# A change to a kernel

A Trainium2 kernel in raw Bass. Each change is traced through the code before it is run; then its result is given, and at the end why.

## The inputs

From the reference program:

~~~python
kernel_name = 'mk_dlrm_tower_d1_rec_r8_602d09'
~~~

The reference program's inputs, by name, type and shape:

~~~text
dense_ctx: float32 [512, 16]
ids: int32 [512, 27]
tbl_0: float32 [125000, 128]
tbl_1: float32 [1000, 128]
tbl_2: float32 [12500, 128]
tbl_3: float32 [12500, 128]
tbl_4: float32 [1250, 128]
tbl_5: float32 [12500, 128]
tbl_6: float32 [12500, 128]
tbl_7: float32 [12500, 128]
tbl_8: float32 [1250, 128]
tbl_9: float32 [12500, 128]
tbl_10: float32 [12500, 128]
tbl_11: float32 [12500, 128]
tbl_12: float32 [1000, 128]
tbl_13: float32 [1000, 128]
tbl_14: float32 [1250, 128]
tbl_15: float32 [1000, 128]
tbl_16: float32 [12500, 128]
tbl_17: float32 [1000, 128]
tbl_18: float32 [1250, 128]
tbl_19: float32 [1000, 128]
tbl_20: float32 [1000, 128]
tbl_21: float32 [1000, 128]
tbl_22: float32 [1000, 128]
tbl_23: float32 [1000, 128]
tbl_24: float32 [1000, 128]
tbl_25: float32 [1000, 128]
tbl_26: float32 [1000, 128]
W_top1: float32 [367, 512]
b_top1: float32 [512]
W_top2: float32 [512, 256]
b_top2: float32 [256]
W_top3: float32 [256, 1]
~~~

## The kernel

This version passes the check below. Lines that stand in the diff are not repeated here, as marked.

~~~python
from contextlib import ExitStack
import numpy as np
import concourse.bass as bass
from concourse import mybir
P = 128
# ... lines 6 to 82 stand in the diff
        def sem(name):
# ... lines 84 to 184 stand in the diff
            sp.wait_ge(stored, 16)
        @block.gpsimd
        def _(pool):
# ... lines 188 to 200 stand in the diff
        @block.tensor
# ... lines 202 to 319 stand in the diff
                    layer2(*x)
                else:
# ... lines 322 to 518 stand in the diff
    for name in arrays:
# ... lines 520 to 526 stand in the diff
~~~

## The check

Each version is built for the chip and then run in the instruction-level simulator with its race detector on. The run must end, and the outputs must be finite and agree with the reference within bounds. A version can fail by a data race, a semaphore race, a deadlock, NaN or inf, wrong values, a read of memory that it has not written, or a refusal by the build. The simulator fills memory that was never written with NaN and refuses most reads of bytes that still belong to an earlier tile.

## Change 1, to the kernel above

~~~diff
--- before.py
+++ after.py
@@ -6,77 +6,48 @@
 T = 4
 B = T * P
 F = 27
-PAIRED = 24
-SLOTS = 32
+RING = F - 1
+HALF = RING // 2
+COLS = HALF + 1
 DENSE = 16
 H1, H2 = 512, 256
-HOT = 9
-WHOLE = 8
-FIRST = 1
+N1, N2 = H1 // P, H2 // P
+KT = 4
+LAST_K = 96
+HOT = 11
 CH = 8
-HR = 125
-BATCH = 2
-RING = 5
+PAIR = 2
+ONEHOTS = 6
+RAWS = 3
+SPLITS = 4
+PER = 4
+GB = 16
 WARM = 4
-RAWS = 4
-SPLITS = 2 * BATCH
-PER = 4
-WG = [[8, 8, 8, 8]] * (T - 1) + [[8, 12, 12]]
-TURNS = 2
-PITCH = 128
-KT = 3
-EXTRA = 2
-N1, N2 = H1 // P, H2 // P
 V = [125000, 1000, 12500, 12500, 1250, 12500, 12500, 12500, 1250, 12500, 12500, 12500, 1000,
      1000, 1250, 1000, 12500, 1000, 1250, 1000, 1000, 1000, 1000, 1000, 1000, 1000, 1000]
-HOT_F = [f for f in range(F) if V[f] == CH * HR][:HOT]
+ROWS = 1000
+HOT_F = [f for f in range(F) if V[f] == ROWS][:HOT]
 GAT_F = [f for f in range(F) if f not in HOT_F]
-SINGLE = F - PAIRED
-ORDER = GAT_F + HOT_F[WHOLE:] + HOT_F[SINGLE:WHOLE] + HOT_F[:SINGLE]
-NG = [len(GAT_F) + (HOT - WHOLE if t < FIRST else 0) for t in range(T)]
-GG = [[list(range(a, min(a + PER, n))) for a in range(0, n, PER)] for n in NG]
-BATCHES = [(list(range(a, min(a + BATCH, WHOLE))), 0, B) for a in range(0, WHOLE, BATCH)] + [
-    ([k], FIRST * P, B) for k in range(WHOLE, HOT)]
+ORDER = GAT_F + HOT_F
+NG = len(GAT_F)
+GG = [list(range(a, min(a + PER, NG))) for a in range(0, NG, PER)]
+PAIRS = [list(range(a, min(a + PAIR, HOT))) for a in range(0, HOT, PAIR)]
 F32 = mybir.dt.float32
 F32R = mybir.dt.float32r
 I32 = mybir.dt.int32
+I16 = mybir.dt.int16
 U32 = mybir.dt.uint32
 ALU = mybir.AluOpType
 ACT = mybir.ActivationFunctionType
-def parts(k):
-    return [(0, CH // 2), (CH // 2, CH)] if k < BATCH else [(0, CH)]
-def pieces(k, c):
-    if k < BATCH:
-        return (c // (CH // 2)) * BATCH + k + 1
-    return BATCH + k + 1
-def loads(b):
-    new = [k for k in BATCHES[b][0] if all(k not in x[0] for x in BATCHES[:b])]
-    return [(k,) + parts(k)[i] for i in range(len(parts(new[0]) if new else [])) for k in new]
-def onehot_place(b, c):
-    serial, n = [], 0
-    for x in range(b + 1):
-        share = 1 if x < WHOLE // BATCH else 2
-        serial += [n + y // share for y in range(CH)]
-        n = serial[-1] + 1
-    v = serial[CH * b + c]
-    before = [i for i, w in enumerate(serial) if w == v - RING]
-    share = 1 if b < WHOLE // BATCH else 2
-    return v % RING, (c % share) * B, before[-1] + 1 if before else 0
-def outputs(t):
-    last = max(b for b, (_, s0, s1) in enumerate(BATCHES) if s0 <= t * P < s1)
-    return sum(len(x[0]) for x in BATCHES[:last + 1])
 STEPS = """
-    hot 0 0, hot 0 1, turn 0 0, hot 1 0, turn 0 1, dense, hot 1 1, turn 0 2, hot 2 0, turn 0 3,
-    hot 2 1, turn 0 4, turn 1 0, hot 3 0, turn 1 1, hot 3 1, turn 1 2, hot 4 0,
-    dots 0 0, turn 1 3, dots 0 1, hot 4 1, dots 0 2, turn 1 4, dots 0 3, turn 2 0,
-    dots 1 0, turn 2 1, dots 1 1, l1 0,
-    dots 1 2, turn 2 2, dots 1 3, turn 2 3, turn 2 4, l2 0, dots 2 0, l3 0, dots 2 1,
-    turn 3 0, l1 1, dots 2 2, dots 2 3, turn 3 1, turn 3 2, l2 1,
-    l1 2, turn 3 3, turn 3 4, l3 1, dots 3 0, dots 3 1, dots 3 2, l2 2, l1 3, l3 2, l2 3, l3 3"""
+    hot 0 0, hot 0 1, turn 0 0, hot 1 0, hot 1 1, turn 0 1, hot 2 0, turn 0 2, hot 2 1, turn 0 3,
+    hot 3 0, turn 1 0, hot 3 1, turn 1 1, hot 4 0, hot 4 1, turn 1 2, hot 5 0, hot 5 1,
+    dots 0 0, dots 0 1, turn 1 3, l1 0, dots 1 0, dots 1 1, l2 0, l3 0, turn 2 0, l1 1, turn 2 1, l2 1, l3 1,
+    turn 2 2, turn 2 3, dots 2 0, dots 2 1, turn 3 0, l1 2, turn 3 1, l2 2, l3 2, turn 3 2, turn 3 3,
+    dots 3 0, dots 3 1, l1 3, l2 3, l3 3"""
 STEPS = [(x.split()[0], *map(int, x.split()[1:])) for x in STEPS.split(",")]
-def build(nc, ids, ids_hot, dense, tables, w1, w1_dense, b1, w2, b2, w3, consts, take_c, out):
-    turns = [x[1:] for x in STEPS if x[0] == "turn"]
-    dots = [x[1:] for x in STEPS if x[0] == "dots"]
+TURNS = [x[1:] for x in STEPS if x[0] == "turn"]
+def build(nc, ids, ids_hot, hot_rows, tables, dense, w1, w2, wb, consts, take_c, out):
     with ExitStack() as ctx:
         def sb(name, shape, dt=F32):
             return ctx.enter_context(nc.sbuf_tensor(name, shape, dt))
@@ -84,101 +55,70 @@
             return ctx.enter_context(nc.semaphore(name))
         ids_sb = sb("ids_sb", [P, T * F], I32)
         csb = sb("csb", [P, P + CH])
-        mask = sb("mask", [P, KT + EXTRA], I32)
+        mask = sb("mask", [P, HALF], I32)
         warm = sb("warm", [P, 512])
-        idsb = sb("idsb", [P, 2, BATCH * B], I32)
-        raw = sb("raw", [P, RAWS, CH, P])
-        hi = sb("hi", [P, SPLITS, CH, P], F32R)
-        lo = sb("lo", [P, SPLITS, CH, P], F32R)
-        onehot = sb("onehot", [P, RING, BATCH * B], F32R)
-        E = sb("E", [P, 2, max(NG), P])
-        eT = sb("eT", [P, B, SLOTS])
-        G = sb("G", [P, T, KT, P])
+        idsb = sb("idsb", [P, HOT, B], I16)
+        raw = sb("raw", [P, RAWS, CH * P])
+        hi = sb("hi", [P, SPLITS, CH * P], F32R)
+        lo = sb("lo", [P, SPLITS, CH * P], F32R)
+        onehot = sb("onehot", [P, ONEHOTS, PAIR * B], F32R)
+        E = sb("E", [P, T, NG, P])
+        eT = sb("eT", [P, B, F])
+        G = sb("G", [P, KT, B])
         w1_sb = sb("w1_sb", [P, KT, H1])
-        w1d = sb("w1d", [P, H1])
-        w1d_parts = sb("w1d_parts", [P, H1], F32R)
-        dense_parts = sb("dense_parts", [P, T, P], F32R)
         w2_sb = sb("w2_sb", [P, N1, H2])
-        wb = sb("wb", [P, N1 + 2 * N2])
-        dn = sb("dn", [P, T, DENSE])
-        dn4 = sb("dn4", [P, T, 4, 32])
-        h1 = sb("h1", [P, 2, N1, P])
-        h2 = sb("h2", [P, 2, N2, P])
+        wb_sb = sb("wb_sb", [P, 2 * N2])
+        h1 = sb("h1", [P, 2, H1])
+        h2 = sb("h2", [P, 2, H2])
         y = sb("y", [P, T])
         ident = csb[:, 0:P]
         ps = ctx.enter_context(nc.psum_tensor("ps", [P, 8, 512], F32))
-        TURN, MLP = 4, 6
+        TURN, DOTS, L1, L2 = 2, 4, 0, 1
         ids_in, const_in, dense_in, w_in = sem("ids_in"), sem("const_in"), sem("dense_in"), sem("w_in")
-        w1d_in = sem("w1d_in")
-        idsb_in = [sem(f"idsb_in{b}") for b in range(len(BATCHES))]
-        piece_in = [sem(f"piece_in{i}") for i in range(sum(len(loads(b)) for b in range(len(BATCHES))))]
-        gathered = {(t, g): sem(f"gathered{t}_{g}") for t in range(T) for g in range(len(GG[t]))}
-        warm_set = sem("warm_set")
+        idsb_in = [sem(f"idsb_in{b}") for b in range(len(PAIRS))]
+        raw_in = [sem(f"raw_in{k}") for k in range(HOT)]
+        gathered = {(t, g): sem(f"gathered{t}_{g}") for t in range(T) for g in range(len(GG))}
+        warm_set, G_zero = sem("warm_set"), sem("G_zero")
         hi_done, lo_done = sem("hi_done"), sem("lo_done")
-        onehot_done, onehot_used, hot_out = sem("onehot_done"), sem("onehot_used"), sem("hot_out")
+        onehot_done, onehot_used = sem("onehot_done"), sem("onehot_used")
+        hot_done, hot_out = sem("hot_done"), sem("hot_out")
         turn_done, turn_out = sem("turn_done"), sem("turn_out")
-        last_turn_out = sem("last_turn_out")
-        dn4_zero, dense_set, dense_turned = sem("dn4_zero"), sem("dense_set"), sem("dense_turned")
-        dense_hi, dense_lo, w1d_hi, w1d_lo = sem("dense_hi"), sem("dense_lo"), sem("w1d_hi"), sem("w1d_lo")
-        dots_done, base_out = sem("dots_done"), sem("base_out")
-        over_done, dots_out = sem("over_done"), sem("dots_out")
-        l1_done, l1_out_s, l1_out_v = sem("l1_done"), sem("l1_out_s"), sem("l1_out_v")
-        l2_done, l2_out_s, l2_out_v = sem("l2_done"), sem("l2_out_s"), sem("l2_out_v")
+        dots_done, base_out, dots_out = sem("dots_done"), sem("base_out"), sem("dots_out")
+        l1_done, l1_out = sem("l1_done"), sem("l1_out")
+        l2_done, l2_out = sem("l2_done"), sem("l2_out")
         l3_done, l3_out, stored = sem("l3_done"), sem("l3_out"), sem("stored")
         block = ctx.enter_context(nc.Block())
-        def window_bank(t, w):
-            return (3 if t == T - 1 else 2) * (w % 2)
-        def own(i, s, first, k, step=4):
-            t, w = dots[i]
-            bank = window_bank(t, w)
-            ng, g0 = WG[t][w], sum(WG[t][:w])
-            src = ps[32 * s:32 * s + 32, bank:bank + ng // 4, :].rearrange("p k c -> p (k c)")
-            src = src[:, 0:ng * PITCH].rearrange("p (g c) -> p g c", c=PITCH)
-            a = s * F + first
-            src = src[:, :, a:a + step * (k - 1) + 1:step].rearrange("p g k -> p k g")
-            return src, slice(4 * g0 + s, 4 * (g0 + ng), 4), ng
         def hot_bank(b, j):
-            return MLP + 1 if b == len(BATCHES) - 1 else (BATCH * b + j) % 4
-        def l1_bank(t, n):
-            return {T - 2: 2, T - 1: 3}.get(t, MLP) + n // 2
-        def l2_bank(t, n):
-            return (0 if t == T - 1 else MLP) + n
-        def l3_bank(t):
-            return 5 if t == T - 1 else MLP
+            return 4 * (b % 2) + j
+        def dots_bank(t):
+            return DOTS + 2 * (t % 2)
+        def spread(t, s, first, n):
+            b0 = dots_bank(t)
+            src = ps[32 * s:32 * s + F, b0:b0 + 2, 0:GB * F].rearrange("p b (g j) -> p j b g", j=F)
+            return src[:, first:first + 4 * (n - 1) + 1:4, :, :]
+        def place(t, s, m, n):
+            c0 = t * P + 32 * s
+            return G[32 * m:32 * m + F, 0:n, c0:c0 + 32].rearrange("p k (b g) -> p k b g", b=2)
         @block.sync
         def _(sp):
             sp.dma_start(ids_sb[:, :], ids).then_inc(ids_in, 16)
-            i = 0
-            for b, (ks, s0, s1) in enumerate(BATCHES):
-                def ids_of_batch():
-                    if b >= 2:
-                        sp.wait_ge(onehot_done, CH * (b - 1))
-                    a0, a1 = ks[0] * B + s0, ks[-1] * B + s1
-                    sp.dma_start(idsb[0:HR, b % 2, 0:a1 - a0],
-                                 ids_hot[:, a0:a1].to_broadcast([HR, a1 - a0])).then_inc(idsb_in[b], 16)
-                if b == 1:
-                    ids_of_batch()
-                for k, c0, c1 in loads(b):
+            sp.dma_start(raw[:, 0, :], hot_rows[:, 0, :]).then_inc(raw_in[0], 16)
+            sp.dma_start(idsb[:, 0:PAIR, :], ids_hot[:, 0:PAIR, :].to_broadcast([P, PAIR, B])).then_inc(idsb_in[0], 16)
+            sp.dma_start(raw[:, 1, :], hot_rows[:, 1, :]).then_inc(raw_in[1], 16)
+            for b in range(1, len(PAIRS)):
+                k0, k1 = PAIRS[b][0], PAIRS[b][-1] + 1
+                sp.dma_start(idsb[:, k0:k1, :],
+                             ids_hot[:, k0:k1, :].to_broadcast([P, k1 - k0, B])).then_inc(idsb_in[b], 16)
+                for k in PAIRS[b]:
                     if k >= RAWS:
-                        sp.wait_ge(lo_done, pieces(k - RAWS, CH - 1))
-                    sp.dma_start(raw[0:HR, k % RAWS, c0:c1, :],
-                                 tables[HOT_F[k]].rearrange("(p c) d -> p c d", c=CH)[:, c0:c1, :]
-                                 ).then_inc(piece_in[i], 16)
-                    i += 1
-                    if i == 1:
-                        ids_of_batch()
-                        sp.dma_start(csb[:, :], consts).then_inc(const_in, 16)
-                if b == 1:
-                    sp.dma_start(dn[:, :, :], dense.rearrange("(p t) f -> p t f", t=T)).then_inc(dense_in, 16)
-                if b >= 2:
-                    ids_of_batch()
+                        sp.wait_ge(lo_done, k - RAWS + 1)
+                    sp.dma_start(raw[:, k % RAWS, :], hot_rows[:, k, :]).then_inc(raw_in[k], 16)
                 if b == 2:
+                    sp.wait_ge(G_zero, 1)
+                    sp.dma_start(G[64:64 + DENSE + 1, KT - 1, :], dense).then_inc(dense_in, 16)
                     sp.dma_start(w1_sb[:, :, :], w1).then_inc(w_in, 16)
-                    sp.dma_start(w1d[:, :], w1_dense).then_inc(w1d_in, 16)
                     sp.dma_start(w2_sb[:, :, :], w2.rearrange("(k p) n -> p k n", p=P)).then_inc(w_in, 16)
-                    sp.dma_start(wb[:, 0:N1], b1).then_inc(w_in, 16)
-                    sp.dma_start(wb[:, N1:N1 + N2], b2).then_inc(w_in, 16)
-                    sp.dma_start(wb[:, N1 + N2:], w3).then_inc(w_in, 16)
+                    sp.dma_start(wb_sb[:, :], wb).then_inc(w_in, 16)
                     sp.dma_start(mask[:, :], take_c).then_inc(w_in, 16)
             sp.wait_ge(l3_out, T)
             sp.dma_start(out.rearrange("(p t) f -> p (t f)", t=T), y[:, :]).then_inc(stored, 16)
@@ -188,13 +128,11 @@
             pool.memset(warm[:, :], 0.0).then_inc(warm_set, 1)
             pool.wait_ge(ids_in, 16)
             for t in range(T):
-                for g, slots in enumerate(GG[t]):
-                    if t >= 2:
-                        pool.wait_ge(turn_done, turns.index((t - 2, g)) + 1)
+                for g, slots in enumerate(GG):
                     for slot in slots:
                         f = ORDER[slot]
                         pool.indirect_dma_start(
-                            out=E[:, t % 2, slot, :], out_offset=None, in_=tables[f],
+                            out=E[:, t, slot, :], out_offset=None, in_=tables[f],
                             in_offset=bass.IndirectOffsetOnAxis(
                                 ap=ids_sb[:, t * F + f:t * F + f + 1].bitcast(U32), axis=0),
                         ).then_inc(gathered[t, g], 16)
@@ -202,118 +140,81 @@
         def _(pe):
             def hot(b, half):
                 if half == 0 and b >= 2:
-                    pe.wait_ge(hot_out, BATCH * (b - 1))
+                    pe.wait_ge(hot_out, PAIR * (b - 1))
                 for c in range(half * CH // 2, (half + 1) * CH // 2):
                     u = CH * b + c
                     pe.wait_ge(onehot_done, u + 1)
-                    ks, s0, s1 = BATCHES[b]
-                    buffer, col, _ = onehot_place(b, c)
-                    for j, k in enumerate(ks):
-                        if c % (CH // 2) == 0:
-                            pe.wait_ge(hi_done, pieces(k, c))
-                            pe.wait_ge(lo_done, pieces(k, c))
-                        cols = onehot[0:HR, buffer, col + j * (s1 - s0):col + (j + 1) * (s1 - s0)]
-                        acc = ps[:, hot_bank(b, j), 0:s1 - s0]
-                        pe.matmul(acc, hi[0:HR, k % SPLITS, c, :], cols,
-                                  start=(c == 0), stop=False)
-                        mm = pe.matmul(acc, lo[0:HR, k % SPLITS, c, :], cols,
-                                       start=False, stop=(c == CH - 1))
+                    for j, k in enumerate(PAIRS[b]):
+                        if c == 0:
+                            pe.wait_ge(lo_done, k + 1)
+                        rows = slice(c * P, (c + 1) * P)
+                        cols = onehot[:, u % ONEHOTS, j * B:(j + 1) * B]
+                        acc = ps[:, hot_bank(b, j), :]
+                        pe.matmul(acc, hi[:, k % SPLITS, rows], cols, start=(c == 0), stop=False)
+                        mm = pe.matmul(acc, lo[:, k % SPLITS, rows], cols, start=False, stop=(c == CH - 1))
                     mm.then_inc(onehot_used, 1)
-            def turn_dense():
-                pe.wait_ge(dense_set, 1)
-                for t in range(T):
-                    mm = pe.transpose(ps[:, MLP, t * P:(t + 1) * P],
-                                      dn4[:, t, :, :].rearrange("p q f -> p (q f)"), ident)
-                mm.then_inc(dense_turned, 1)
             def turn(t, g):
-                i = turns.index((t, g))
-                pe.wait_ge(gathered[t, g], 16 * len(GG[t][g]))
-                if i >= TURNS:
-                    pe.wait_ge(turn_out, i - TURNS + 1)
-                for q, slot in enumerate(GG[t][g]):
-                    mm = pe.transpose(ps[:, TURN + i % TURNS, q * P:(q + 1) * P],
-                                      E[:, t % 2, slot, :], ident)
+                i = TURNS.index((t, g))
+                pe.wait_ge(gathered[t, g], 16 * len(GG[g]))
+                if i >= 2:
+                    pe.wait_ge(turn_out, i - 1)
+                for q, slot in enumerate(GG[g]):
+                    mm = pe.transpose(ps[:, TURN + i % 2, q * P:(q + 1) * P], E[:, t, slot, :], ident)
                 mm.then_inc(turn_done, 1)
-            def window(t, w):
-                i = dots.index((t, w))
-                if w == 0:
-                    if t == T - 1:
-                        pe.wait_ge(turn_out, len(turns) - 1)
-                        pe.wait_ge(last_turn_out, 1)
-                    else:
-                        pe.wait_ge(turn_out, turns.index((t, len(GG[t]) - 1)) + 1)
-                    if t in (0, FIRST):
-                        pe.wait_ge(hot_out, outputs(t))
-                if i >= 2:
-                    pe.wait_ge(dots_out, i if (t, w) == (T - 1, 0) else i - 1)
-                if (t, w) == (T - 1, 1):
-                    pe.wait_ge(l1_out_s, N1 * t)
-                for g in range(WG[t][w]):
-                    c0 = t * P + 4 * (sum(WG[t][:w]) + g)
-                    at = (g % 4) * PITCH
-                    mm = pe.matmul(ps[:, window_bank(t, w) + g // 4, at:at + 4 * F],
-                                   eT[:, c0:c0 + 4, :].rearrange("p s f -> p (s f)"),
-                                   eT[:, c0:c0 + 4, 0:F], start=True, stop=True)
+            def dots(t, half):
+                if half == 0:
+                    pe.wait_ge(turn_out, TURNS.index((t, len(GG) - 1)) + 1)
+                    if t == 0:
+                        pe.wait_ge(hot_out, HOT)
+                    if t >= 2:
+                        pe.wait_ge(dots_out, 4 * (t - 1))
+                for g in range(GB):
+                    for s in range(4):
+                        c = t * P + 32 * s + GB * half + g
+                        mm = pe.matmul(ps[32 * s:32 * s + F, dots_bank(t) + half, g * F:(g + 1) * F],
+                                       eT[:, c, :], eT[:, c, :], start=True, stop=True)
                 mm.then_inc(dots_done, 1)
             def layer1(t):
                 if t == 0:
-                    pe.wait_ge(hot_out, outputs(T - 1))
-                    pe.wait_ge(w_in, 96)
-                    pe.wait_ge(w1d_lo, 2)
-                    pe.wait_ge(dense_lo, 1)
-                elif t < T - 2:
-                    pe.wait_ge(l3_out, t)
+                    pe.wait_ge(w_in, 64)
+                    pe.wait_ge(dense_in, 16)
                 else:
-                    pe.wait_ge(dots_out, dots.index((t, len(WG[t]) - 1 if t == T - 2 else 1)) + 1)
-                for n in range(N1):
-                    pe.matmul(ps[:, l1_bank(t, n), n * P:(n + 1) * P],
-                              w1d_parts[:, n * P:(n + 1) * P], dense_parts[:, t, :],
-                              start=(n % 2 == 0), stop=False, skip_group_check=True)
-                pe.wait_ge(dots_out, dots.index((t, len(WG[t]) - 1)) + 1)
+                    pe.wait_ge(l1_out, t)
+                pe.wait_ge(dots_out, 4 * (t + 1))
                 for n in range(N1):
                     for k in range(KT):
-                        mm = pe.matmul(ps[:, l1_bank(t, n), n * P:(n + 1) * P],
-                                       w1_sb[:, k, n * P:(n + 1) * P], G[:, t, k, :],
-                                       start=False, stop=(k == KT - 1), skip_group_check=True)
-                    if n % 2:
-                        mm.then_inc(l1_done, 1)
+                        rows = LAST_K if k == KT - 1 else P
+                        mm = pe.matmul(ps[:, L1, n * P:(n + 1) * P], w1_sb[0:rows, k, n * P:(n + 1) * P],
+                                       G[0:rows, k, t * P:(t + 1) * P], start=(n == 0 and k == 0),
+                                       stop=(k == KT - 1), skip_group_check=True)
+                mm.then_inc(l1_done, 1)
             def layer2(t):
-                if t == T - 2:
+                if t:
                     pe.wait_ge(l3_out, t)
-                for k in range(N1):
-                    if t < T - 1:
-                        pe.wait_ge(l1_out_s, N1 * (t + 1))
-                    elif k < 2:
-                        pe.wait_ge(l1_out_s, N1 * t + k + 1)
-                    else:
-                        pe.wait_ge(l1_out_v, 1)
-                    for n in range(N2):
-                        mm = pe.matmul(ps[:, l2_bank(t, n), n * P:(n + 1) * P],
-                                       w2_sb[:, k, n * P:(n + 1) * P], h1[:, t % 2, k, :],
-                                       start=(k == 0), stop=(k == N1 - 1),
-                                       skip_group_check=True)
+                pe.wait_ge(l1_out, t + 1)
+                for n in range(N2):
+                    for k in range(N1):
+                        mm = pe.matmul(ps[:, L2, n * P:(n + 1) * P], w2_sb[:, k, n * P:(n + 1) * P],
+                                       h1[:, t % 2, k * P:(k + 1) * P], start=(n == 0 and k == 0),
+                                       stop=(k == N1 - 1), skip_group_check=True)
                 mm.then_inc(l2_done, 1)
             def layer3(t):
-                pe.wait_ge(l2_out_s, t + 1)
-                if t == T - 1:
-                    pe.wait_ge(l2_out_v, 1)
+                pe.wait_ge(l2_out, t + 1)
                 for k in range(N2):
-                    mm = pe.matmul(ps[:, l3_bank(t), 0:1], h2[:, t % 2, k, :],
-                                   wb[:, N1 + N2 + k:N1 + N2 + k + 1], start=(k == 0), stop=(k == N2 - 1))
+                    mm = pe.matmul(ps[:, L2, H2:H2 + 1], h2[:, t % 2, k * P:(k + 1) * P],
+                                   wb_sb[:, N2 + k:N2 + k + 1], start=(k == 0), stop=(k == N2 - 1))
                 mm.then_inc(l3_done, 1)
             pe.wait_ge(warm_set, 1)
             for _ in range(WARM):
-                pe.matmul(ps[:, MLP, :], warm[:, 0:P], warm[:, :], start=True, stop=True)
+                pe.matmul(ps[:, 7, :], warm[:, 0:P], warm[:, :], start=True, stop=True)
             pe.wait_ge(const_in, 16)
             for kind, *x in STEPS:
                 if kind == "hot":
                     hot(*x)
-                elif kind == "dense":
-                    turn_dense()
                 elif kind == "turn":
                     turn(*x)
                 elif kind == "dots":
-                    window(*x)
+                    dots(*x)
                 elif kind == "l1":
                     layer1(*x)
                 elif kind == "l2":
@@ -322,197 +223,132 @@
                     layer3(*x)
         @block.vector
         def _(dve):
-            def low(k, c0, c1):
-                dve.wait_ge(hi_done, pieces(k, c0))
-                if k >= SPLITS:
-                    dve.wait_ge(onehot_used, CH * ((k - SPLITS) // BATCH + 1))
-                dve.tensor_tensor(lo[0:HR, k % SPLITS, c0:c1, :], raw[0:HR, k % RAWS, c0:c1, :],
-                                  hi[0:HR, k % SPLITS, c0:c1, :].bitcast(F32), ALU.subtract
-                                  ).then_inc(lo_done, 1)
+            def low(k):
+                dve.wait_ge(hi_done, k + 1)
+                dve.tensor_tensor(lo[:, k % SPLITS, :], raw[:, k % RAWS, :],
+                                  hi[:, k % SPLITS, :].bitcast(F32), ALU.subtract).then_inc(lo_done, 1)
             def columns(b, c):
-                ks, s0, s1 = BATCHES[b]
-                n = len(ks) * (s1 - s0)
-                buffer, col, used = onehot_place(b, c)
+                u, n = CH * b + c, len(PAIRS[b]) * B
                 if c == 0:
                     dve.wait_ge(idsb_in[b], 16)
-                if used:
-                    dve.wait_ge(onehot_used, used)
-                dve.tensor_scalar(onehot[0:HR, buffer, col:col + n], idsb[0:HR, b % 2, 0:n],
-                                  csb[0:HR, P + c:P + c + 1], None, ALU.is_equal
-                                  ).then_inc(onehot_done, 1)
-            dve.memset(dn4[:, :, :, :], 0.0).then_inc(dn4_zero, 1)
+                if u >= ONEHOTS:
+                    dve.wait_ge(onehot_used, u - ONEHOTS + 1)
+                k0 = PAIRS[b][0]
+                dve.tensor_scalar(onehot[:, u % ONEHOTS, 0:n],
+                                  idsb[:, k0:k0 + len(PAIRS[b]), :].rearrange("p k s -> p (k s)"),
+                                  csb[:, P + c:P + c + 1], None, ALU.is_equal).then_inc(onehot_done, 1)
             dve.wait_ge(const_in, 16)
-            for b in range(len(BATCHES)):
-                mine = loads(0) if b == 0 else []
-                following = loads(b + 1) if b + 1 < len(BATCHES) else []
+            for b in range(len(PAIRS)):
                 for c in range(CH):
                     columns(b, c)
-                    while mine and c in (0, 3) and len(mine) > (len(loads(0)) // 2 if c == 0 else 0):
-                        low(*mine.pop(0))
-                    if following and c in (5, 7):
-                        low(*following.pop(0))
-                    if b == 1 and c == 1:
-                        dve.wait_ge(dense_in, 16)
-                        dve.wait_ge(dn4_zero, 1)
-                        dve.tensor_copy(dn4[:, :, :, 0:DENSE],
-                                        dn[:, :, :].unsqueeze(2).to_broadcast([P, T, 4, DENSE])
-                                        ).then_inc(dense_set, 1)
-                    if b == 2 and c == 1:
-                        dve.wait_ge(dense_hi, 1)
-                        dve.tensor_tensor(dense_parts[64:P, :, :],
-                                          ps[64:P, MLP, :].rearrange("p (t b) -> p t b", t=T),
-                                          dense_parts[64:P, :, :].bitcast(F32), ALU.subtract
-                                          ).then_inc(dense_lo, 1)
-            dve.wait_ge(w1d_hi, 1)
-            for q in (1, 3):
-                rows = slice(32 * q, 32 * q + 32)
-                dve.tensor_tensor(w1d_parts[rows, :], w1d[rows, :], w1d_parts[rows, :].bitcast(F32),
-                                  ALU.subtract).then_inc(w1d_lo, 1)
-            dve.wait_ge(w_in, 96)
-            for i, (t, w) in enumerate(dots):
-                if (t, w) == (T - 1, 0):
-                    dve.wait_ge(turn_done, len(turns))
-                    s0, ns, bank = GG[t][-1][0], len(GG[t][-1]), TURN + (len(turns) - 1) % TURNS
-                    dve.tensor_copy(eT[:, t * P:(t + 1) * P, s0:s0 + ns],
-                                    ps[:, bank, 0:ns * P].rearrange("p (f b) -> p b f", f=ns)
-                                    ).then_inc(last_turn_out, 1)
+                    if b == 0 and c < len(PAIRS[0]):
+                        low(PAIRS[0][c])
+                    if b == 0 and c == 3:
+                        dve.memset(G[:, :, :], 0.0).then_inc(G_zero, 1)
+                    if b + 1 < len(PAIRS) and c in (4, 6) and (c - 4) // 2 < len(PAIRS[b + 1]):
+                        low(PAIRS[b + 1][(c - 4) // 2])
+            dve.wait_ge(w_in, 64)
+            for t in range(T):
                 for s in range(4):
-                    dve.wait_ge(base_out, 4 * i + s + 1)
+                    dve.wait_ge(base_out, 4 * t + s + 1)
                     for m in range(4):
-                        src, cols, ng = own(i, s, m, KT)
+                        n = 4 if m == 0 else 3
                         op = dve.copy_predicated(
-                            G[32 * m:32 * m + 32, t, :, cols],
-                            mask[32 * m:32 * m + 32, 0:KT].unsqueeze(2).to_broadcast([32, KT, ng]), src)
-                        if m == 0:
-                            op.then_inc(over_done, 1)
-                    src, cols, ng = own(i, s, F - EXTRA, EXTRA, step=1)
-                    dve.wait_ge(over_done, 4 * i + s + 1)
-                    op = dve.copy_predicated(G[0:32, t, 0:EXTRA, cols],
-                                             mask[0:32, KT:].unsqueeze(2).to_broadcast([32, EXTRA, ng]), src)
-                op.then_inc(dots_out, 1)
-            dve.wait_ge(l1_done, 2 * T)
-            for k in (2, 3):
-                op = dve.tensor_scalar(h1[:, (T - 1) % 2, k, :], ps[:, l1_bank(T - 1, k), k * P:(k + 1) * P],
-                                       wb[:, k:k + 1], 0.0, ALU.add, ALU.max)
-            op.then_inc(l1_out_v, 1)
-            dve.wait_ge(l2_done, T)
-            dve.tensor_scalar(h2[:, (T - 1) % 2, 1, :], ps[:, l2_bank(T - 1, 1), P:2 * P], wb[:, N1 + 1:N1 + 2], 0.0,
-                              ALU.add, ALU.max).then_inc(l2_out_v, 1)
+                            place(t, s, m, n),
+                            mask[32 * m:32 * m + F, m:m + 4 * (n - 1) + 1:4].unsqueeze(2).unsqueeze(3)
+                            .to_broadcast([F, n, 2, GB]), spread(t, s, m, n))
+                    op.then_inc(dots_out, 1)
         @block.scalar
         def _(act):
-            def high(i, k, c0, c1):
-                act.wait_ge(piece_in[i], 16)
+            act.dma_start(csb[:, :], consts).then_inc(const_in, 16)
+            def high(k):
+                act.wait_ge(raw_in[k], 16)
                 if k >= SPLITS:
-                    act.wait_ge(onehot_used, CH * ((k - SPLITS) // BATCH + 1))
-                act.copy(hi[0:HR, k % SPLITS, c0:c1, :], raw[0:HR, k % RAWS, c0:c1, :]).then_inc(hi_done, 1)
-            following = list(enumerate(x for b in range(len(BATCHES)) for x in loads(b)))
-            for _ in loads(0) + loads(1):
-                i, x = following.pop(0)
-                high(i, *x)
+                    act.wait_ge(hot_done, (k - SPLITS) // PAIR + 1)
+                act.copy(hi[:, k % SPLITS, :], raw[:, k % RAWS, :]).then_inc(hi_done, 1)
+            for k in range(SPLITS):
+                high(k)
             for kind, a, b in ((*x, 0, 0)[:3] for x in STEPS):
-                if kind == "dense":
-                    act.wait_ge(dense_turned, 1)
-                    act.copy(dense_parts[:, :, :],
-                             ps[:, MLP, :].rearrange("p (t b) -> p t b", t=T)).then_inc(dense_hi, 1)
-                if (kind, a, b) == ("hot", len(BATCHES) - 2, 0):
-                    act.wait_ge(w1d_in, 16)
-                    act.copy(w1d_parts[:, :], w1d[:, :]).then_inc(w1d_hi, 1)
-                if kind == "hot":
-                    if b == 1:
-                        act.wait_ge(onehot_used, CH * (a + 1))
-                    if following and (b == 1 or a > 0):
-                        i, x = following.pop(0)
-                        high(i, *x)
-                    if b == 1:
-                        ks, s0, s1 = BATCHES[a]
-                        for j, k in enumerate(ks):
-                            slot = ORDER.index(HOT_F[k])
-                            places = eT[:, s0:s1, slot:slot + 1 if slot < PAIRED else SLOTS:SINGLE]
-                            act.copy(places, ps[:, hot_bank(a, j), 0:s1 - s0].unsqueeze(2)
-                                     .to_broadcast([P, s1 - s0, places.shape[2]])).then_inc(hot_out, 1)
-                elif kind == "turn" and (a, b) != turns[-1]:
-                    s0, ns = GG[a][b][0], len(GG[a][b])
-                    i = turns.index((a, b))
+                if kind == "hot" and b == 1:
+                    act.wait_ge(onehot_used, CH * (a + 1))
+                    for j, k in enumerate(PAIRS[a]):
+                        act.copy(eT[:, :, NG + k], ps[:, hot_bank(a, j), :]).then_inc(hot_out, 1)
+                    for k in range(SPLITS + PAIR * a, min(SPLITS + PAIR * (a + 1), HOT)):
+                        high(k)
+                elif kind == "turn":
+                    s0, ns = GG[b][0], len(GG[b])
+                    i = TURNS.index((a, b))
                     act.wait_ge(turn_done, i + 1)
                     act.copy(eT[:, a * P:(a + 1) * P, s0:s0 + ns],
-                             ps[:, TURN + i % TURNS, 0:ns * P].rearrange("p (f b) -> p b f", f=ns)).then_inc(turn_out, 1)
-                elif kind == "dots":
-                    i = dots.index((a, b))
-                    act.wait_ge(dots_done, i + 1)
+                             ps[:, TURN + i % 2, 0:ns * P].rearrange("p (f b) -> p b f", f=ns)).then_inc(turn_out, 1)
+                elif kind == "dots" and b == 1:
+                    act.wait_ge(dots_done, 2 * (a + 1))
                     for s in range(4):
                         for m in range(4):
-                            src, cols, _ = own(i, s, PAIRED // 2 + m, KT)
-                            op = act.copy(G[32 * m:32 * m + 32, a, :, cols], src)
+                            n = 4 if m < 2 else 3
+                            op = act.copy(place(a, s, m, n), spread(a, s, HALF + m, n))
                         op.then_inc(base_out, 1)
                 elif kind == "l1":
-                    for k in range(N1 if a < T - 1 else 2):
-                        if k % 2 == 0:
-                            act.wait_ge(l1_done, 2 * a + k // 2 + 1)
-                        act.activation(h1[:, a % 2, k, :], ps[:, l1_bank(a, k), k * P:(k + 1) * P], ACT.Relu,
-                                       bias=wb[:, k:k + 1]).then_inc(l1_out_s, 1)
+                    act.wait_ge(l1_done, a + 1)
+                    act.activation(h1[:, a % 2, :], ps[:, L1, :], ACT.Relu).then_inc(l1_out, 1)
                 elif kind == "l2":
                     act.wait_ge(l2_done, a + 1)
-                    for k in range(N2 if a < T - 1 else 1):
-                        op = act.activation(h2[:, a % 2, k, :], ps[:, l2_bank(a, k), k * P:(k + 1) * P],
-                                            ACT.Relu, bias=wb[:, N1 + k:N1 + k + 1])
-                    op.then_inc(l2_out_s, 1)
+                    for n in range(N2):
+                        op = act.activation(h2[:, a % 2, n * P:(n + 1) * P], ps[:, L2, n * P:(n + 1) * P],
+                                            ACT.Relu, bias=wb_sb[:, n:n + 1])
+                    op.then_inc(l2_out, 1)
                 elif kind == "l3":
                     act.wait_ge(l3_done, a + 1)
-                    act.copy(y[:, a:a + 1], ps[:, l3_bank(a), 0:1]).then_inc(l3_out, 1)
+                    act.copy(y[:, a:a + 1], ps[:, L2, H2:H2 + 1]).then_inc(l3_out, 1)
+def column_mask():
+    mask = np.zeros((4, 32, HALF), np.int32)
+    for k in range(HALF):
+        mask[:, k + 1:k + HALF + 1, k] = 1
+    return mask.reshape(P, HALF)
 def first_layer_rows():
-    rows = np.full((P, KT), -1)
-    def put(column, place, m, k):
-        slot = place if place < F else PAIRED + (place - PAIRED) % SINGLE
-        a, b = sorted((ORDER[column], ORDER[slot]))
-        rows[32 * m + place, k] = b * (b - 1) // 2 + a
-    half = PAIRED // 2
-    for c in range(half):
-        m, k = c % 4, c // 4
-        for d in range(1, half + 1):
-            put(c, (c + d) % PAIRED, m, k)
-        for d in range(1, half):
-            put(c + half, (c + half + d) % PAIRED, m, k)
-        for i in range(SINGLE):
-            put(c, PAIRED + i, m, k)
-            put(c + half, F + i, m, k)
-    put(25, 30, 0, 0)
-    put(26, 30, 0, 1)
-    put(26, 31, 0, 1)
+    rows = np.full((32, COLS), -1)
+    for k in range(HALF):
+        for i in range(RING):
+            if i != k:
+                j = k if k + 1 <= i <= k + HALF else k + HALF
+                a, b = sorted((ORDER[i], ORDER[j]))
+                rows[i, k] = b * (b - 1) // 2 + a
+    for i in range(RING):
+        a, b = sorted((ORDER[i], ORDER[RING]))
+        rows[i, HALF] = b * (b - 1) // 2 + a
     assert sorted(rows[rows >= 0]) == list(range(F * (F - 1) // 2))
     return rows
-def column_mask():
-    mask = np.zeros((P, KT + EXTRA), np.int32)
-    for c in range(PAIRED // 2):
-        mask[32 * (c % 4) + c + 1:32 * (c % 4) + c + PAIRED // 2 + 1, c // 4] = 1
-        mask[32 * (c % 4) + PAIRED:32 * (c % 4) + F, c // 4] = 1
-    mask[30, KT:] = 1
-    mask[31, KT + 1] = 1
-    return mask
 def kernel(**inputs):
     import concourse.bacc as bacc
     from concourse.bass_utils import run_bass_kernel_spmd
     W1 = np.asarray(inputs["W_top1"])
     rows = first_layer_rows()
-    w1 = np.zeros((P, KT, H1), W1.dtype)
-    w1[rows >= 0] = W1[rows[rows >= 0]]
-    w1_dense = np.zeros((4, 32, H1), W1.dtype)
-    w1_dense[:, 0:DENSE] = W1[F * (F - 1) // 2:]
+    w1 = np.zeros((4, 32, KT, H1), W1.dtype)
+    for k in range(COLS):
+        used = rows[:, k] >= 0
+        w1[k % 4, used.nonzero()[0], k // 4] = W1[rows[used, k]]
+    w1[2, 0:DENSE, KT - 1] = W1[F * (F - 1) // 2:]
+    w1[2, DENSE, KT - 1] = np.asarray(inputs["b_top1"])
     ids = np.asarray(inputs["ids"])
     consts = np.concatenate([np.eye(P), CH * np.arange(P)[:, None] + np.arange(CH)], 1).astype(np.float32)
+    hot_rows = np.zeros((HOT, P, CH * P), np.float32)
+    for k, f in enumerate(HOT_F):
+        hot_rows[k, 0:ROWS // CH] = np.asarray(inputs[f"tbl_{f}"]).reshape(ROWS // CH, CH * P)
+    dense = np.ones((DENSE + 1, B), np.float32)
+    dense[0:DENSE] = np.asarray(inputs["dense_ctx"]).reshape(P, T, DENSE).transpose(2, 1, 0).reshape(DENSE, B)
     arrays = {
         "ids": ids.reshape(P, T * F),
-        "ids_hot": ids.reshape(P, T, F)[:, :, HOT_F].transpose(2, 1, 0).reshape(1, HOT * B),
-        "dense": inputs["dense_ctx"],
-        "w1": w1,
-        "w1_dense": w1_dense.reshape(P, H1),
-        "b1": np.asarray(inputs["b_top1"]).reshape(N1, P).T,
+        "ids_hot": ids.reshape(P, T, F)[:, :, HOT_F].transpose(2, 1, 0).reshape(1, HOT, B).astype(np.int16),
+        "hot_rows": hot_rows.transpose(1, 0, 2),
+        "dense": dense,
+        "w1": w1.reshape(P, KT, H1),
         "w2": inputs["W_top2"],
-        "b2": np.asarray(inputs["b_top2"]).reshape(N2, P).T,
-        "w3": np.asarray(inputs["W_top3"]).reshape(N2, P).T,
+        "wb": np.concatenate([np.asarray(inputs["b_top2"]).reshape(N2, P).T,
+                              np.asarray(inputs["W_top3"]).reshape(N2, P).T], 1),
         "consts": consts,
         "mask": column_mask(),
     }
-    for f in range(F):
+    for f in GAT_F:
         arrays[f"tbl_{f}"] = inputs[f"tbl_{f}"]
     nc = bacc.Bacc("TRN2", target_bir_lowering=False, num_devices=1)
     aps = {}
@@ -520,7 +356,7 @@
         a = arrays[name] = np.ascontiguousarray(arrays[name])
         aps[name] = nc.dram_tensor(f"in_{name}", a.shape, mybir.dt.from_np(a.dtype), kind="ExternalInput").ap()
     out = nc.dram_tensor("out", (B, 1), F32, kind="ExternalOutput").ap()
-    build(nc, aps["ids"], aps["ids_hot"], aps["dense"], [aps[f"tbl_{f}"] for f in range(F)], aps["w1"],
-          aps["w1_dense"], aps["b1"], aps["w2"], aps["b2"], aps["w3"], aps["consts"], aps["mask"], out)
+    build(nc, aps["ids"], aps["ids_hot"], aps["hot_rows"], {f: aps[f"tbl_{f}"] for f in GAT_F}, aps["dense"],
+          aps["w1"], aps["w2"], aps["wb"], aps["consts"], aps["mask"], out)
     r = run_bass_kernel_spmd(nc, [{f"in_{n}": a for n, a in arrays.items()}], core_ids=[0])
     return r.results[0]["out"]
~~~

### Trace

1. Hunks in order.
   - Constants: T=4, NG, GG, PAIRS, ONEHOTS=6, RAWS=3, SPLITS=4, a new STEPS list.
   - Buffers and semaphores: int16 `idsb` holding all 11 hot features, `E` with one slot per t, `eT` [P,512,27], `G` [P,4,512]. New semaphores are `raw_in`, `G_zero`, `hot_done`, `l1_out`, `l2_out`. PSUM: TURN 2/3, DOTS 4..7, L1 0, L2 1, hot 0/1 and 4/5.
   - sync: loads of `hot_rows`, `idsb`, `dense`, weights.
   - gpsimd: gathers without a reuse wait.
   - tensor: hot, turn, dots and the layers rewritten.
   - vector: `low`, `columns`, the memset of G, predicated copies.
   - scalar: csb load, `high`, evacuations.
   - Host: table layout, weight rows, mask, build call.

2. Constants. V equals 1000 at features 1, 12, 13, 15, 17 and 19 to 26, 13 in all; HOT takes 11, so NG=16 and GG is four groups of four. PAIRS is [0,1],[2,3],[4,5],[6,7],[8,9],[10]. TURNS lists (0,0) to (3,3), 16 entries in order. HALF=13, COLS=14.

3. Space in bytes per partition: ids 432, csb 544, mask 52, warm 2048, idsb 11264, raw 12288, hi 16384, lo 16384, onehot 24576, E 32768, eT 55296, G 8192, w1 8192, w2 4096, wb 16, h1 4096, h2 2048, y 16. The sum is 198692. The Trainium skill's SBUF page leaves about 208 KiB (212992) on trn2, so about 14 KB is free.

4. Are the new operands legal? `tensor_scalar` reads int16 `idsb` with an fp32 [P,1] pointer scalar; the vector engine converts stream elements to fp32, and ids below 1000 are exact. Partitions 125 to 127 compare with 1000 and up, match nothing, and their `hot_rows` are zeros. Dots outputs are 27 partitions at 32*s, a legal column tile. A half is 16*27=432 fp32, inside a bank. `place` and `spread` both give [27,n,2,16]; the mask slice for m=0 is 0:13:4, four columns, and for m=3 is 3:12:4, three. No refusal follows.

5. The sync queue. raw 0, idsb 0, raw 1, idsb 1, raw 2 go without a wait. For k=3 `sp.wait_ge(lo_done, k - RAWS + 1)` needs lo_done 1; slot 0 was read by `high(0)` and `low(0)`, and `low` itself waits hi_done, so both readers are finished. k=4 needs 2, k=5 needs 3. At b=2, `G_zero` needs the memset, issued at b=0, c=3. w_in gets w1, w2, wb, mask: 4*16=64, matching both waits. The dense load has its own semaphore.

6. The vector queue. b=0: c=0 gives `columns(0,0)`, `low(0)`; c=1 `low(1)`; c=3 memset; c=4 `low(2)`; c=6 `low(3)`. Each `low(k)` waits `hi_done` k+1. `columns` at u=6 waits onehot_used 1, at u=7 waits 2. At b=1, c=4 comes `low(4)`, which needs hi_done 5. The old wait on `onehot_used` before writing lo is gone from `low`; is lo[0] overwritten early? Not if hi_done 5 implies the matmuls of pair 0 are over, which rests on the scalar queue's waits ahead of the copy in `high(4)`.

7. The scalar queue. The csb load, then `for k in range(SPLITS): high(k)` gives hi_done 4 after raw_in[0..3]; k=3 needs lo_done 1, which needs only hi_done 1, const_in and idsb_in[0], all reachable. Then STEPS: "hot 0 0" does nothing, "hot 0 1" waits `onehot_used` 8, copies banks 0 and 1 into eT (hot_out 2), then loops k over range(4,6) and calls `high(4)`.

8. `high(4)`: raw_in[4] arrives after lo_done 2. Next, k >= SPLITS, so `act.wait_ge(hot_done, (k - SPLITS) // PAIR + 1)` asks for hot_done 1. Who increments hot_done? The name stands in the declaration `hot_done, hot_out = sem("hot_done"), sem("hot_out")` and in this wait. The natural producer is the tensor queue's `hot`, whose only increment is `mm.then_inc(onehot_used, 1)`. Going through each other `then_inc` of that queue: turn_done, dots_done, l1_done, l2_done, l3_done. Vector: lo_done, onehot_done, G_zero, dots_out. Scalar: const_in, hi_done, hot_out, turn_out, base_out, l1_out, l2_out, l3_out. Pool: warm_set, gathered. Sync: the DMA semaphores. None names hot_done.

9. Could an unseen line hold the increment? The code outside the hunks is only the imports and `P = 128` at the top, `def sem(name):`, the tail of the sync block with the gpsimd header, `@block.tensor`, the `layer2` dispatch lines, and `for name in arrays:`. All of these are printed, and the body of `hot` lies wholly inside a hunk. So hot_done stays 0.

10. Consequence on the other queues. The scalar queue stops in `high(4)` with hi_done at 4. Vector stops at `low(4)`, after `columns(1,4)`. The tensor queue runs hot 0, turn 0 0, hot 1 0, then enters hot 1 1 with c=4 (onehot_done 13 is given by `columns(1,4)`), and at c=5 needs onehot_done 14, which vector never issues. Sync waits at k=7 for lo_done 5, never reached, so the store never happens.

11. Could a race be met before this stop? hot(0) accumulates in banks 0/1, read by scalar after onehot_used 8; hot(1) goes to banks 4/5; turn (0,0) uses bank 2; the warm matmuls use bank 7, touched only by the tensor engine. onehot slots wait on u-5 uses. The question of step 6 closes on the stalled side: `low(4)` never runs, so lo[0] is not overwritten. E has a slot for every (t, slot), so gathers never reuse bytes. The G memset precedes the dense load through `G_zero`. Each semaphore reached so far has one producer engine, or full multiples of 16 awaited. No race shows.

12. Remaining places, briefly. L1 and L2 bank reuse, h1 parity, `dots_out` 4*(t-1) and `first_layer_rows` are all reached only after the stop, so their correctness does not decide. The stop is certain on every schedule: the wait in `high(4)` has no producer at all. The forecast is a deadlock, with the scalar queue waiting on hot_done 1 and the others behind it.

Verdict before the run: it deadlocks (chance of passing: 2 in 100).

### Result

The version deadlocked.

~~~text
DeadlockException: Deadlock detected!
simulate(): machine quiescent with 43 timeline(s) still parked — deadlock:
  core 0 I-1302: parked on SemWait { wait: SyncWait { sync_type: semaphore, id: 139, ant_name: Some("hi_done"), wait_mode: sem_ge_imm, wait_value: Some(5), wait_reg: None }, receive_overhead_ns: 7 }
  core 0 I-1486: parked on SemWait { wait: SyncWait { sync_type: semaphore, id: 143, ant_name: Some("hot_done"), wait_mode: sem_ge_imm, wait_value: Some(1), wait_reg: None }, receive_overhead_ns: 8 }
  core 0 I-1661: parked on SemWait { wait: SyncWait { sync_type: semaphore, id: 96, ant_name: Some("barrier_Pool_Activation_PE_DVE_SP_gather"), wait_mode: sem_ge_imm, wait_value: Some(4), wait_reg: None }, receive_overhead_ns: 8 }
  core 0 I-366: parked on SemWait { wait: SyncWait { sync_type: semaphore, id: 141, ant_name: Some("onehot_done"), wait_mode: sem_ge_imm, wait_value: Some(14), wait_reg: None }, receive_overhead_ns: 29 }
[cut]
~~~

## Trying a fix

Steps 8 to 10 found this fault. I-1486, parked on `hot_done` at 1, is the wait in `high(4)`; I-1302, on `hi_done` 5, is `low(4)`; I-366, on `onehot_done` 14, is the tensor queue. The message is cut after these. The wait needs a produced count.

~~~diff
--- before.py
+++ after.py
@@ -265,5 +265,5 @@
                 act.wait_ge(raw_in[k], 16)
                 if k >= SPLITS:
-                    act.wait_ge(hot_done, (k - SPLITS) // PAIR + 1)
+                    act.wait_ge(onehot_used, CH * ((k - SPLITS) // PAIR + 1))
                 act.copy(hi[:, k % SPLITS, :], raw[:, k % RAWS, :]).then_inc(hi_done, 1)
             for k in range(SPLITS):
~~~

`onehot_used` rises once per chunk, after both features' matmuls, so 8 for `high(4)` and 32 for `high(10)` mean that the earlier readers of the `hi` and `lo` slots are done. The scalar queue has already waited for the same count before each call, so no new cycle arises. `low` stays ordered through `hi_done`. The risk is a hidden fault in the 27-partition dots, the predicated copies or the layers, none reached before; traced by hand, their counts and banks hold. Chance of passing: 88 in 100.

The patched version passed the check.

The run confirms that the deadlock is gone and that the later steps end with accepted values; the patched version was not run on a chip. The patch cures the fault and adds no ordering. Inside the step loop, `act.wait_ge(onehot_used, CH * (a + 1))` already waits for the same count before each `high(k)`, so deleting the new wait looks possible too, though no run tested that. The declaration of `hot_done` is now unused.

## Why change 1 failed

The deciding rule comes from the code: a `wait_ge` for 1 or more on a semaphore that nobody raises never ends. Before the change, `high` and `low` each waited for `onehot_used` from `k >= SPLITS` on, a count that the tensor queue raises. The Trainium skill's page on debugging hangs lists unsatisfiable semaphore waits as a cause, so a chip would hang too (not run).

The trace in hindsight. The forecast of a deadlock was right. Steps 8 and 9 decided it and hold: the list of `then_inc` targets lacks `hot_done`, and the lines outside the hunks cannot hold one. Step 12 is false about `first_layer_rows`: it and its assert run on the host before the build, not after the stop, and since the run reached the simulator the assert held; only the use of the rows in layer 1 comes after the stop. Step 12 also left the later bank reuse and the weight rows unexamined; the patched version settles them for the check only, not for a chip. No second fault showed, and nothing rested on left-out lines or a guess.

To carry over. When a rewrite of a multi-queue kernel gives a buffer-reuse wait a new semaphore name, list every `then_inc` on that name and compare its highest count with the largest value waited for; a declaration and a wait alone leave the queue stopped at the first reuse.
